# A change to a kernel

A Trainium2 kernel in raw Bass. Each change is traced through the code before it is run; then its result is given, and at the end why.

## The inputs

From the reference program:

~~~python
kernel_name = 'mk_early_fusion_d1_tok_img768_r4_c3cc66'
~~~

The reference program's inputs, by name, type and shape:

~~~text
x: float32 [8, 3, 512, 192]
txt: float32 [8, 32, 192]
L0_tok_freq_bands: float32 [6]
L0_tok_W: float32 [192, 6912]
L0_attn_w_qkv: float32 [12, 3, 192, 64]
L0_attn_w_o: float32 [768, 192]
L0_ffn_phi: float32 [4, 256, 192]
L0_ffn_w1: float32 [4, 192, 768]
L0_ffn_b1: float32 [4, 768]
L0_ffn_w2: float32 [4, 768, 192]
L0_ffn_b2: float32 [4, 192]
~~~

## The kernel

This version passes the check below. Parts that the changes do not touch are left out, as marked.

~~~python
from contextlib import ExitStack
import concourse.bass as bass
from concourse import mybir
F32 = mybir.dt.float32
F32R = mybir.dt.float32r
ACT = mybir.ActivationFunctionType
ALU = mybir.AluOpType
AXX = mybir.AxisListType.X
AXXY = mybir.AxisListType.XY
P = 128
NB, NX, NT, D = 8, 512, 32, 192
N = NX + NT
TQ = [128, 128, 128, 128, 32]
NTILE = len(TQ)
HALF = N // 2
D1 = D - P
BANDS = 6
CH = 5
NKU = (CH - 1) * 2 * BANDS + BANDS
EPS = 1e-5
MAGIC = 12582912.0
TWO_PI = 6.2831845
HALF_PI = 1.5707963
NH, HD = 12, 64
NP = NH // 2
NE, NS, FH = 4, 256, 768
ES = NE * NS
NM = ES // P
FM = FH // P
class Tally:
    def __init__(self, sem, per):
        self.sem, self.per = sem, per
    def start(self, eng, ahead=0):
        if self.per > ahead:
            eng.sem_inc(self.sem, self.per - ahead)
    def wait(self, eng, it, k):
        eng.wait_ge(self.sem, it * self.per + (self.per + k))
def tok_phase(nc, sem, h, aps):
    x_d, w_d, f_d, txt_d = aps
    NU = CH * 3
    SLOTS = 3
# ... lines 42 to 44 left out
    with ExitStack() as ctx:
        def sb(name, shape, dt=F32):
            return ctx.enter_context(nc.sbuf_tensor(name, shape, dt))
# ... lines 48 to 56 left out
        acc = [ctx.enter_context(nc.psum_tensor(f"tok_acc{t}", [P, 512], F32)) for t in range(4)]
# ... lines 58 to 73 left out
        def _(sp):
            for c in range(CH):
                x_in[c].start(sp)
            sp.dma_start(freq[:, :], f_d).then_inc(f_in, 16)
            for c in range(CH):
                sp.dma_start(x[:, c, :], x_d[0, c]).then_inc(x_in[c].sem, 16)
            sp.dma_start(w[:, :, :].rearrange("p k n -> p (k n)"), w_d).then_inc(w_in, 16)
            sp.dma_start(h[0:NT, NTILE - 1:NB * NTILE:NTILE, :],
                         txt_d.rearrange("b n d -> n b d")).then_inc(txt_in, 16)
            with sp.Fori(0, NB - 1) as b:
                for c in range(CH):
                    src = x_d[bass.ds(b + 1, 1), c].rearrange("o p n -> (o p) n")
                    x_used.wait(sp, b, c + 1)
                    sp.dma_start(x[:, c, :], src).then_inc(x_in[c].sem, 16)
            sp.wait_ge(w_in, 16)
            sp.wait_ge(txt_in, 16)
        @block.vector
        def _(dve):
            for s in (x_used, shifted_ok, whole_ok, turn_ok, abs_ok):
                s.start(dve)
            dve.memset(sc[0:D1, 0:1], TWO_PI)
            dve.memset(sc[D1:P, 0:1], -TWO_PI)
            dve.memset(sc[0:D1, 1:2], 0.0)
            dve.memset(sc[D1:P, 1:2], HALF_PI)
            dve.memset(sc[:, 2:3], HALF_PI).then_inc(const_ok, 1)
            dve.wait_ge(f_in, 16)
            with dve.Fori(0, NB) as b:
                for u in range(NU):
                    c, jp, s = u // 3, u % 3, u % SLOTS
                    if jp == 0:
                        x_in[c].wait(dve, b, 16)
                    turn_ok.wait(dve, b, 2 * u)
                    for jj in range(2):
                        j = 2 * jp + jj
                        dve.tensor_scalar(shifted[:, jj, :], x[:, c, :], freq[:, j:j + 1], MAGIC,
                                          ALU.mult, ALU.add).then_inc(shifted_ok.sem, 1)
                    shifted_ok.wait(dve, b, 2 * u + 2)
                    dve.tensor_scalar(whole[:, :, :], shifted[:, :, :], MAGIC, None,
                                      ALU.subtract).then_inc(whole_ok.sem, 1)
                    whole_ok.wait(dve, b, u + 1)
                    prev = u - SLOTS
                    feat_ok.wait(dve, b, made[prev + 1] if prev >= 0 else made[prev + NU + 1] - made[-1])
                    for jj in range(2):
                        j = 2 * jp + jj
                        dve.scalar_tensor_tensor(turn[:, s, jj, :], x[:, c, :], freq[:, j:j + 1],
                                                 whole[:, jj, :], ALU.mult,
                                                 ALU.subtract).then_inc(turn_ok.sem, 1)
                    turn_ok.wait(dve, b, 2 * u + 2)
                    if c < CH - 1:
                        dve.scalar_tensor_tensor(absturn[:, s, :, :], turn[:, s, :, :], -1.0, turn[:, s, :, :],
                                                 ALU.mult, ALU.max).then_inc(abs_ok.sem, 1)
                    else:
                        dve.scalar_tensor_tensor(turn[D1:P, s, :, :], turn[D1:P, s, :, :], -1.0,
                                                 turn[D1:P, s, :, :], ALU.mult,
                                                 ALU.max).then_inc(abs_ok.sem, 1)
                    if jp == 2:
                        dve.sem_inc(x_used.sem, 1)
        @block.scalar
        def _(act):
            feat_ok.start(act)
            acc_out.start(act)
            act.wait_ge(const_ok, 1)
            with act.Fori(0, NB) as b:
                for u in range(NU):
                    c, s = u // 3, u % SLOTS
                    feat_used.wait(act, b, u - SLOTS + 1)
                    if c < CH - 1:
                        turn_ok.wait(act, b, 2 * u + 2)
                        act.activation(feat[:, s, 0, :, :], turn[:, s, :, :], ACT.Sin,
                                       scale=TWO_PI).then_inc(feat_ok.sem, 1)
                        abs_ok.wait(act, b, u + 1)
                        act.activation(feat[:, s, 1, :, :], absturn[:, s, :, :], ACT.Sin, bias=sc[:, 2:3],
                                       scale=-TWO_PI).then_inc(feat_ok.sem, 1)
                    else:
                        abs_ok.wait(act, b, u + 1)
                        act.activation(feat[:, s, 0, :, :], turn[:, s, :, :], ACT.Sin, bias=sc[:, 1:2],
                                       scale=sc[:, 0:1]).then_inc(feat_ok.sem, 1)
                for t in range(4):
                    if t < 3:
                        acc_ok.wait(act, b, t + 1)
                    else:
                        feat_used.wait(act, b, NU)
                    act.activation(h[:, bass.ds(b * NTILE + t, 1), :].rearrange("p o d -> p (o d)"),
                                   acc[t][:, 0:D], ACT.Copy).then_inc(acc_out.sem, 1)
        @block.tensor
        def _(pe):
            feat_used.start(pe)
            acc_ok.start(pe)
            pe.wait_ge(w_in, 16)
            with pe.Fori(0, NB) as b:
                k = 0
                for u in range(NU):
                    c, s = u // 3, u % SLOTS
                    for kind in range(2 if c < CH - 1 else 1):
                        feat_ok.wait(pe, b, made[u] + kind + 1)
                        for jj in range(2):
                            for t in range(4):
                                if k == 0:
                                    acc_out.wait(pe, b, t - 3)
                                last = pe.matmul(acc[t][:, 0:D], feat[:, s, kind, jj, t * P:(t + 1) * P],
                                                 w[:, k, :], start=(k == 0), stop=(k == NKU - 1))
                                if k == NKU - 1 and t < 3:
                                    last.then_inc(acc_ok.sem, 1)
                            k += 1
                    last.then_inc(feat_used.sem, 1)
def rows_of(h, batch, t, c0=0, c1=D):
    rows = h[0:TQ[t], bass.ds(batch * NTILE + t, 1), c0:c1]
    return rows.rearrange("p o d -> p (o d)")
class LayerNorm:
    def __init__(self, sem, name, h, hn, stats, mv, rstd):
        self.h, self.hn, self.stats, self.mv, self.rstd = h, hn, stats, mv, rstd
        self.pieces = [(0, D, 0)] + ([(P, D, D)] if hn.shape[2] > D else [])
        self.stats_ok = Tally(sem(name + "_stats"), NTILE)
        self.mv_ok = Tally(sem(name + "_mv"), NTILE)
        self.rstd_ok = Tally(sem(name + "_rstd"), 2)
        self.hn_ok = Tally(sem(name + "_hn"), NTILE)
        self.taken = sem(name + "_taken")
    def start(self, dve, ahead):
        for s in (self.stats_ok, self.mv_ok, self.hn_ok):
            s.start(dve, s.per if ahead else 0)
    def sums(self, dve, batch, t):
        dve.bn_stats(self.stats[0:TQ[t], t, :], rows_of(self.h, batch, t)).then_inc(self.stats_ok.sem, 1)
    def moments(self, dve, it, t):
        self.stats_ok.wait(dve, it, t + 1)
        take_wait(dve, self.taken)
        dve.bn_aggr(self.mv[0:TQ[t], t, :], self.stats[0:TQ[t], t, :]).then_inc(self.mv_ok.sem, 1)
    def scale(self, pool, it):
        self.mv_ok.wait(pool, it, NTILE)
        take_wait(pool, self.taken)
        pool.tensor_scalar(self.rstd[:, 0, :], self.mv[:, :, 1], EPS, None, ALU.add).then_inc(self.rstd_ok.sem, 1)
        self.rstd_ok.wait(pool, it, 1)
        pool.tensor_tensor(self.rstd[:, 1, :], self.rstd[:, 0, :], self.rstd[:, 2, :],
                           ALU.pow).then_inc(self.rstd_ok.sem, 1)
    def apply(self, dve, it, batch, t):
        self.rstd_ok.wait(dve, it, 2)
        for c0, c1, o in self.pieces:
            last = dve.tensor_scalar(self.hn[0:TQ[t], t, o:o + c1 - c0], rows_of(self.h, batch, t, c0, c1),
                                     self.mv[0:TQ[t], t, 0:1], self.rstd[0:TQ[t], 1, t:t + 1],
                                     ALU.subtract, ALU.mult)
        last.then_inc(self.hn_ok.sem, 1)
    def whole(self, dve, it, batch):
        for t in range(NTILE):
            self.sums(dve, batch, t)
        for t in range(NTILE):
            self.moments(dve, it, t)
        for t in range(NTILE):
            self.apply(dve, it, batch, t)
def ahead(it):
    return isinstance(it, int)
def take_wait(eng, taken):
    eng.sem_inc(taken, 1)
def attn_order():
    steps = []
    for n in range(NH + 2):
        old, older = 0 <= n - 1 < NH, 0 <= n - 2 < NH
        for i in range(NTILE):
            if i == 1 and older:
                steps.append(("PV", n - 2, 4))
            if n < NH:
                steps.append(("S", n, i))
            if n == 0:
                steps.append(("V", i))
            if old:
                steps += [("T", n - 1, u) for u in {0: [], 1: [0, 1], 2: [2], 3: [3], 4: [4, 5]}[i]]
            if i == 0 and older:
                steps += [("PV", n - 2, 2), ("PV", n - 2, 3)]
            if i >= 3 and old:
                steps.append(("PV", n - 1, i - 3))
            if i == (0 if n % 2 else 2) and n // 2 + 1 < NP:
                steps.append(("QK", n // 2 + 1, n % 2))
            if i in (2, 3) and n == 10:
                steps.append(("TR", i - 2))
            if i in (2, 3) and n == 11:
                steps.append(("QK", 0, i - 2))
            if i == 3 and older:
                steps.append(("Y", n - 2))
            if n in (6, 7, 8):
                steps.append((("LS", "LM", "LA")[n - 6], i))
    return steps
def swapped(steps, first, second):
    out, at = [], None
    for s in steps:
        if s[0] == first and at is not None:
            out.insert(at, s)
            at += 1
        else:
            out.append(s)
            at = len(out) - 1 if s[0] == second else None
    return out
def attn_phase(nc, sem, h, aps):
    w0_d, w1_d, wo_d = aps
    W3 = 3 * NH * HD
    steps = attn_order()
    slot_of = {s: i for i, s in enumerate(x for x in steps if x[0] in ("TR", "QK", "S", "Y"))}
    bank_of = {s: i for i, s in enumerate(x for x in steps if x[0] in ("T", "Y"))}
    slot_users = list(slot_of)
    act_steps = swapped(steps, "T", "S")
    PRO = [("TR", 0), ("TR", 1), ("QK", 0, 0), ("QK", 0, 1)]
    qk_index = {s: i for i, s in enumerate(x for x in steps if x[0] == "QK")}
    NSLOT, NBANK = len(slot_of), len(bank_of)
    with ExitStack() as ctx:
        def sb(name, shape, dt=F32):
            return ctx.enter_context(nc.sbuf_tensor(name, shape, dt))
        def ps(name, shape):
            return ctx.enter_context(nc.psum_tensor(name, shape, F32))
        ident = sb("at_ident", [P, P])
        hn = sb("at_hn", [P, NTILE, 2 * P])
        stats = sb("at_stats", [P, NTILE, 6])
        mv = sb("at_mv", [P, NTILE, 2])
        rstd = sb("at_rstd", [P, 3, NTILE])
        x0h, x0l, x1s = (sb(n, [P, N], F32R) for n in ("at_x0h", "at_x0l", "at_x1s"))
        w0h, w0l, w1h = (sb(n, [P, W3], F32R) for n in ("at_w0h", "at_w0l", "at_w1h"))
        w1l = sb("at_w1l", [D1, W3], F32R)
        woh, wol = (sb(n, [P, NH, D], F32R) for n in ("at_woh", "at_wol"))
        qk_h = sb("at_qk_h", [P, 2, N], F32R)
        q_l = sb("at_q_l", [P, N], F32R)
        k_l = sb("at_k_l", [P, 2, N], F32R)
        q_s = sb("at_q_s", [P, 2, 2, N], F32R)
        k_s = sb("at_k_s", [P, 2, 2, N], F32R)
        v_s = sb("at_v_s", [P, NTILE, NH, 2 * HD], F32R)
        prob = sb("at_prob", [P, 2, NTILE, N])
        pt_h, pt_l = (sb(n, [P, NTILE, N], F32R) for n in ("at_pt_h", "at_pt_l"))
        o_h, o_l = (sb(n, [P, N], F32R) for n in ("at_o_h", "at_o_l"))
        negmax, rowsum, rinv = (sb(n, [P, NH, NTILE]) for n in ("at_negmax", "at_rowsum", "at_rinv"))
        slots = [ps(f"at_slot{i}", [P, 2, 512]) for i in range(2)]
        banks = [ps(f"at_bank{i}", [P, 512]) for i in range(2)]
        o_ps = ps("at_o", [P, 2, 512])
        stage = prob[:, :, :, :].rearrange("p a t n -> p (a t n)")
        w_in = [sem(f"at_w_in{i}") for i in range(3)]
        ident_ok = sem("at_ident_ok")
        w_hi, w_lo, w_sent = sem("at_w_hi"), sem("at_w_lo"), sem("at_const")
        ln = LayerNorm(sem, "at_ln", h, hn, stats, mv, rstd)
        slot_full = Tally(sem("at_slot_full"), NSLOT)
        bank_full = Tally(sem("at_bank_full"), NBANK)
        o_full = Tally(sem("at_o_full"), NH)
        v_full = Tally(sem("at_v_full"), NTILE)
        tr_h, tr_l = Tally(sem("at_tr_h"), 2), Tally(sem("at_tr_l"), 2)
        v_h, v_l = Tally(sem("at_v_h"), NTILE), Tally(sem("at_v_l"), NTILE)
        proj_h, proj_l = Tally(sem("at_proj_h"), NH), Tally(sem("at_proj_l"), NH)
        stacked = [Tally(sem(f"at_stacked{i}"), NP // 2 * 128) for i in range(2)]
        max_ok = Tally(sem("at_max_ok"), NH * NTILE)
        exp_ok = Tally(sem("at_exp_ok"), NH * NTILE)
        ptr_h, ptr_l = Tally(sem("at_ptr_h"), NH * 6), Tally(sem("at_ptr_l"), NH * 6)
        out_h, out_l = Tally(sem("at_out_h"), NH), Tally(sem("at_out_l"), NH)
        rinv_ok = Tally(sem("at_rinv_ok"), NH)
        added = Tally(sem("at_added"), 2 * NH)
        taken = sem("at_taken")
        pro_full = sem("at_pro_full")
        block = ctx.enter_context(nc.Block())
        def stack_count(p):
            return (p + 1) // 2 * 128
        def pair_before(p):
            return (p - 1) % NP
        def full_wait(eng, it, step):
            if ahead(it):
                eng.wait_ge(pro_full, PRO.index(step) + 1)
            else:
                slot_full.wait(eng, it, slot_of[step] + 1)
        def transposed(dst, k, i):
            bank = banks[k % 2]
            if i == 0:
                return [(dst[:, 0:4, NX:N], bank[:, 0:P].rearrange("p (t n) -> p t n", n=NT)),
                        (dst[0:NT, 4, NX:N], bank[0:NT, P:P + NT])]
            kw = TQ[i - 1]
            return [(dst[0:kw, i - 1, 0:NX], bank[0:kw, :])]
        def slot_view(k, tq, width):
            return slots[k % 2][0:tq, :, 0:width]
        def v_halves(t):
            return [o_ps[:, a, :] for a in range(2)] if t % 2 == 0 else [banks[a][:, :] for a in range(2)]
        def wait_slot_free(eng, b, k):
            for back in range(1, NSLOT + 1):
                if (k - back) % NSLOT % 2 == k % 2:
                    break
            unit = slot_users[(k - back) % NSLOT]
            kind = unit[0]
            tally, count = {
                "TR": lambda: (tr_l, unit[1] + 1),
                "QK": lambda: (proj_l, qk_index[unit] + 1),
                "S": lambda: (exp_ok, unit[1] * NTILE + unit[2] + 1),
                "Y": lambda: (added, 2 * unit[1] + 1),
            }[kind]()
            tally.wait(eng, b, count - (tally.per if k < back else 0))
        def wait_bank_free(eng, b, k):
            prev = (k - 2) % NBANK
            unit = list(bank_of)[prev]
            if unit[0] == "T":
                ptr_l.wait(eng, b, unit[1] * 6 + unit[2] + 1 - (ptr_l.per if k < 2 else 0))
            else:
                added.wait(eng, b, 2 * unit[1] + 2 - (added.per if k < 2 else 0))
        @block.sync
        def _(sp):
            stacked[0].start(sp, 128)
            stacked[1].start(sp)
            sp.dma_start(stage[:, 0:W3], w0_d).then_inc(w_in[0], 16)
            sp.dma_start(stage[:, W3:2 * W3], w1_d).then_inc(w_in[1], 16)
            sp.wait_ge(w_lo, 2)
            sp.dma_start(stage[:, 0:NH * D], wo_d).then_inc(w_in[2], 16)
            def stack(it, p):
                s = stacked[p % 2].sem
                a, z = slice(0, HD), slice(HD, P)
                proj_l.wait(sp, it, qk_index[("QK", p, 0)] + 1)
                for dst, src in ((q_s[a, p % 2, 0], qk_h[a, 0]), (q_s[z, p % 2, 0], q_l[a]),
                                 (q_s[z, p % 2, 1], qk_h[z, 0]), (q_s[a, p % 2, 1], q_l[z])):
                    sp.dma_start(dst.bitcast(F32), src.bitcast(F32)).then_inc(s, 16)
                proj_h.wait(sp, it, qk_index[("QK", p, 1)] + 1)
                for dst, src in ((k_s[a, p % 2, 0], qk_h[a, 1]), (k_s[z, p % 2, 0], qk_h[a, 1]),
                                 (k_s[z, p % 2, 1], qk_h[z, 1]), (k_s[a, p % 2, 1], qk_h[z, 1])):
                    sp.dma_start(dst.bitcast(F32), src.bitcast(F32)).then_inc(s, 16)
            stack(-1, 0)
            with sp.Fori(0, NB) as b:
                for p in [*range(1, NP), 0]:
                    stack(b, p)
            sp.wait_ge(stacked[0].sem, (NB + 1) * stacked[0].per)
        @block.gpsimd
        def _(pool):
            ln.rstd_ok.start(pool, 2)
            pool.memset(ident[:, :], 0.0).then_inc(ident_ok, 1)
            pool.memset(rstd[:, :, :], -0.5).then_inc(ident_ok, 1)
            pool.memset(mv[:, :, :], 1.0).then_inc(ident_ok, 1)
            pool.memset(rowsum[:, :, :], 1.0).then_inc(ident_ok, 1)
            pool.wait_ge(ident_ok, 4)
            pool.affine_select(out=ident[:, :], in_=ident[:, :], compare_op=ALU.not_equal, fill=1.0, base=0,
                               pattern=[[-1, P]], channel_multiplier=1).then_inc(ident_ok, 1)
            ln.scale(pool, -1)
            with pool.Fori(0, NB) as b:
                ln.scale(pool, b)
        @block.scalar
        def _(act):
            for s in (v_h, exp_ok, ptr_h, out_h):
                s.start(act)
            tr_h.start(act, 2)
            proj_h.start(act, 2)
            act.wait_ge(w_in[0], 16)
            act.activation(w0h[:, :], stage[:, 0:W3], ACT.Copy).then_inc(w_hi, 1)
            act.wait_ge(w_in[1], 16)
            act.activation(w1h[:, :], stage[:, W3:2 * W3], ACT.Copy).then_inc(w_hi, 1)
            act.wait_ge(w_in[2], 16)
            act.activation(woh[:, :, :].rearrange("p h d -> p (h d)"), stage[:, 0:NH * D],
                           ACT.Copy).then_inc(w_hi, 1)
            act.wait_ge(ident_ok, 5)
            act.wait_ge(w_lo, 3)
            def run(order, b):
                for step in order:
                    kind = step[0]
                    if kind == "TR":
                        full_wait(act, b, step)
                        src = slots[slot_of[step] % 2][:, :, :].rearrange("p a n -> p (a n)")[:, 0:N]
                        act.activation((x1s if step[1] else x0h)[:, :], src, ACT.Copy).then_inc(tr_h.sem, 1)
                    elif kind == "V":
                        t = step[1]
                        v_full.wait(act, b, t + 1)
                        for a in range(2):
                            src = v_halves(t)[a][0:TQ[t], 0:6 * HD].rearrange("p (h n) -> p h n", n=HD)
                            last = act.activation(v_s[0:TQ[t], t, 6 * a:6 * a + 6, 0:HD], src, ACT.Copy)
                        last.then_inc(v_h.sem, 1)
                    elif kind == "QK":
                        p, m = step[1:]
                        full_wait(act, b, step)
                        if not ahead(b):
                            stacked[pair_before(p) % 2].wait(act, b, stack_count(pair_before(p)))
                        act.activation(qk_h[:, m, :].rearrange("p (a n) -> p a n", a=2), slot_view(slot_of[step], P, HALF),
                                       ACT.Copy, scale=(0.125 if m == 0 else 1.0)).then_inc(proj_h.sem, 1)
                    elif kind == "S":
                        n, i = step[1:]
                        tq = TQ[i]
                        max_ok.wait(act, b, n * NTILE + i + 1)
                        act.activation(prob[0:tq, n % 2, i, :].rearrange("p (a n) -> p a n", a=2),
                                       slot_view(slot_of[step], tq, HALF), ACT.Exp, bias=negmax[0:tq, n, i:i + 1],
                                       accum_out=rowsum[0:tq, n, i:i + 1]).then_inc(exp_ok.sem, 1)
                    elif kind == "T":
                        n, i = step[1:]
                        bank_full.wait(act, b, bank_of[step] + 1)
                        for dst, src in transposed(pt_h, bank_of[step], i):
                            last = act.activation(dst, src, ACT.Copy)
                        last.then_inc(ptr_h.sem, 1)
                    elif kind == "PV" and step[2] == NTILE - 1:
                        o_full.wait(act, b, step[1] + 1)
                        act.activation(o_h[:, :].rearrange("p (a n) -> p a n", a=2), o_ps[:, :, 0:HALF],
                                       ACT.Copy).then_inc(out_h.sem, 1)
            run([s for s in PRO], -1)
            with act.Fori(0, NB) as b:
                run(act_steps, b)
        @block.vector
        def _(dve):
            for s in (v_l, max_ok, ptr_l, out_l, rinv_ok, added):
                s.start(dve)
            ln.start(dve, True)
            tr_l.start(dve, 2)
            proj_l.start(dve, 2)
            dve.wait_ge(w_hi, 1)
            dve.tensor_tensor(w0l[:, :], stage[:, 0:W3], w0h[:, :].bitcast(F32), ALU.subtract).then_inc(w_lo, 1)
            dve.wait_ge(w_hi, 2)
            dve.tensor_tensor(w1l[:, :], stage[0:D1, W3:2 * W3], w1h[0:D1, :].bitcast(F32),
                              ALU.subtract).then_inc(w_lo, 1)
            dve.wait_ge(w_hi, 3)
# ... lines 469 to 472 left out
            def run(order, b):
                for step in order:
# ... lines 475 to 493 left out
                    elif kind == "V":
                        t = step[1]
                        v_h.wait(dve, b, t + 1)
                        for a in range(2):
                            src = v_halves(t)[a][0:TQ[t], 0:6 * HD].rearrange("p (h n) -> p h n", n=HD)
# ... lines 499 to 502 left out
                    elif kind == "QK":
# ... lines 504 to 506 left out
                        dve.scalar_tensor_tensor(low, slot_view(slot_of[step], P, HALF), (1.0 if m else 0.125),
                                                 qk_h[:, m, :].rearrange("p (a n) -> p a n", a=2).bitcast(F32),
                                                 ALU.mult, ALU.subtract).then_inc(proj_l.sem, 1)
                    elif kind == "S":
                        n, i = step[1:]
                        tq = TQ[i]
                        full_wait(dve, b, step)
                        dve.tensor_reduce(negmax[0:tq, n, i:i + 1], slot_view(slot_of[step], tq, HALF), AXXY,
                                          ALU.max, negate=True).then_inc(max_ok.sem, 1)
                    elif kind == "T":
                        n, i = step[1:]
                        ptr_h.wait(dve, b, n * 6 + i + 1)
                        for (dst, src), (high, _) in zip(transposed(pt_l, bank_of[step], i),
                                                         transposed(pt_h, bank_of[step], i)):
                            last = dve.tensor_tensor(dst, src, high.bitcast(F32), ALU.subtract)
                        last.then_inc(ptr_l.sem, 1)
                        if i == 0:
                            exp_ok.wait(dve, b, (n + 1) * NTILE)
                            dve.reciprocal(rinv[:, n, :], rowsum[:, n, :]).then_inc(rinv_ok.sem, 1)
                    elif kind == "PV" and step[2] == NTILE - 1:
                        out_h.wait(dve, b, step[1] + 1)
                        dve.tensor_tensor(o_l[:, :].rearrange("p (a n) -> p a n", a=2), o_ps[:, :, 0:HALF],
                                          o_h[:, :].rearrange("p (a n) -> p a n", a=2).bitcast(F32),
                                          ALU.subtract).then_inc(out_l.sem, 1)
                    elif kind == "Y":
                        n = step[1]
                        rinv_ok.wait(dve, b, n + 1)
                        added.wait(dve, b, 2 * n)
                        full_wait(dve, b, step)
                        for t, tq in enumerate(TQ):
                            if t < 4:
                                src = slots[slot_of[step] % 2][0:tq, t // 2, (t % 2) * D:(t % 2 + 1) * D]
                            else:
                                bank_full.wait(dve, b, bank_of[step] + 1)
                                src = banks[bank_of[step] % 2][0:tq, 0:D]
                            row = rows_of(h, b, t)
                            last = dve.scalar_tensor_tensor(row, src, rinv[0:tq, n, t:t + 1], row, ALU.mult, ALU.add)
                            if t >= 3:
                                last.then_inc(added.sem, 1)
            ln.whole(dve, -1, 0)
            run(PRO, -1)
            with dve.Fori(0, NB) as b:
                run(steps, b)
        @block.tensor
        def _(pe):
            for s in (slot_full, bank_full, o_full, v_full):
                s.start(pe)
            pe.wait_ge(w_lo, 3)
            pe.wait_ge(ident_ok, 5)
            def run(order, b):
                for step in order:
                    kind = step[0]
                    done = slot_full.sem if not ahead(b) else pro_full
                    if step in slot_of:
                        slot = slots[slot_of[step] % 2]
                        if not ahead(b):
                            wait_slot_free(pe, b, slot_of[step])
                        elif PRO.index(step) == 1:
                            tr_l.wait(pe, b, 1)
                        elif PRO.index(step) == 3:
                            proj_l.wait(pe, b, qk_index[step])
                    if kind == "TR":
                        m = step[1]
                        ln.hn_ok.wait(pe, b, NTILE)
                        take_wait(pe, taken)
                        flat = slot[:, :, :].rearrange("p a n -> p (a n)")
                        for t, tq in enumerate(TQ):
                            last = pe.transpose(flat[:, t * P:t * P + tq], hn[0:tq, t, m * P:(m + 1) * P],
                                                ident[0:tq, 0:tq])
                        last.then_inc(done, 1)
                    elif kind == "V":
                        t = step[1]
                        if t == 0:
                            tr_l.wait(pe, b, 0)
                            out_l.wait(pe, b, 0)
                        elif t == 1:
                            ptr_l.wait(pe, b, 0)
                            added.wait(pe, b, 0)
                        else:
                            v_l.wait(pe, b, t - 1)
                        rows = slice(t * P, t * P + TQ[t])
                        for a in range(2):
                            cols = slice(2 * NH * HD + a * 6 * HD, 2 * NH * HD + (a + 1) * 6 * HD)
                            terms = [(x0h[:, rows], w0h[:, cols]), (x0l[:, rows], w0h[:, cols]),
                                     (x0h[:, rows], w0l[:, cols]), (x1s[:, rows], w1h[:, cols]),
                                     (x1s[0:D1, rows], w1l[:, cols])]
                            for j, (lhs, rhs) in enumerate(terms):
                                last = pe.matmul(v_halves(t)[a][0:TQ[t], 0:6 * HD], lhs, rhs,
                                                 start=(j == 0), stop=(j == 4))
                        last.then_inc(v_full.sem, 1)
                    elif kind == "QK":
                        p, m = step[1:]
                        if p == 0:
# ... lines 600 to 623 left out
                    elif kind == "T":
# ... lines 625 to 627 left out
                        if k == 0:
                            v_l.wait(pe, b, NTILE)
                        exp_ok.wait(pe, b, (n + 1) * NTILE)
                        take_wait(pe, taken)
                        bank = banks[k % 2]
                        if i == 0:
# ... lines 634 to 636 left out
                        else:
                            kw = TQ[i - 1]
                            for t in range(4):
                                last = pe.transpose(bank[0:kw, t * P:(t + 1) * P],
                                                    prob[:, n % 2, t, (i - 1) * P:(i - 1) * P + kw], ident[:, :])
                        last.then_inc(bank_full.sem, 1)
                    elif kind == "PV":
                        n, t = step[1:]
# ... lines 645 to 657 left out
                    elif kind == "Y":
                        n = step[1]
                        out_l.wait(pe, b, n + 1)
                        for t, tq in enumerate(TQ):
                            if t < 4:
                                dst = slot[0:tq, t // 2, (t % 2) * D:(t % 2 + 1) * D]
                            else:
                                wait_bank_free(pe, b, bank_of[step])
                                dst = banks[bank_of[step] % 2][0:tq, 0:D]
                            rows = slice(t * P, t * P + tq)
                            for j, (lhs, rhs) in enumerate(((o_h, woh), (o_l, woh), (o_h, wol))):
                                last = pe.matmul(dst, lhs[:, rows], rhs[:, n, :], start=(j == 0), stop=(j == 2))
                            if t == 3:
                                last.then_inc(done, 1)
                        last.then_inc(bank_full.sem, 1)
            run(PRO, -1)
            with pe.Fori(0, NB) as b:
                run(steps, b)
def ffn_order():
    order = [("L", t) for t in range(NTILE)] + [("LT", m) for m in range(NM)]
    order += [("CT", 0), ("CT", 1)] + [("DT", t) for t in range(NTILE)] + [("CT", m) for m in (2, 3, 4)]
    order += [("SL", 0), ("SL", 1)] + [("CT", m) for m in (5, 6, 7)]
    for e in range(NE):
        order += [("H", e, 0), ("H", e, 1)] + ([("Y", e - 1)] if e else [])
    return order + [("TR", 0), ("TR", 1), ("Y", NE - 1)] + [("O", t) for t in range(NTILE)]
def ffn_phase(nc, sem, h, aps):
    phi0_d, phi1_d, w1a_d, w1b_d, b1_d, w2_d, b2_d, out_d = aps
    order = ffn_order()
    NU = len(order)
    at = {u: i for i, u in enumerate(order)}
# ... lines 688 to 695 left out
    with ExitStack() as ctx:
        def sb(name, shape, dt=F32):
            return ctx.enter_context(nc.sbuf_tensor(name, shape, dt))
# ... lines 699 to 718 left out
        slots = [ctx.enter_context(nc.psum_tensor(f"ff_slot{i}", [P, 1024], F32)) for i in range(4)]
# ... lines 720 to 726 left out
        taken = sem("ff_taken")
        pro_full = sem("ff_pro_full")
        ln = LayerNorm(sem, "ff_ln", h, hn, stats, mv, rstd)
# ... lines 730 to 747 left out
        def inverse(dve, b, m):
            disp_exp.wait(dve, b, m + 1)
            dve.reciprocal(rd[:, m:m + 1], sumd[:, m:m + 1]).then_inc(rd_ok.sem, 1)
        def normalise(eng, b, m):
            rd_ok.wait(eng, b, m + 1)
            take_wait(eng, ln.taken if m % 2 else taken)
            eng.tensor_scalar(disp[:, m, :], disp[:, m, :], rd[:, m:m + 1], None,
                              ALU.mult).then_inc((odd_ok if m % 2 else even_ok).sem, 1)
        def released(u):
            return {
                "TR": lambda: (tr_l, u[1] + 1),
                "L": lambda: (comb_ok, u[1] + 1),
                "LT": lambda: (disp_exp, u[1] + 1),
                "CT": lambda: (ct_out, u[1] + 1),
                "DT": lambda: (dt_out, u[1] + 1),
                "SL": lambda: (sl_l, u[1] + 1),
                "H": lambda: (hid_ok, 2 * u[1] + u[2] + 1),
                "Y": lambda: (y_ok, u[1] + 1),
                "O": lambda: (fin_ok, u[1] + 1),
            }[u[0]]()
        def slot(u):
            return slots[place[u]]
        def full_wait(eng, it, u):
            if ahead(it):
                eng.wait_ge(pro_full, u[1] + 1)
            else:
                full.wait(eng, it, at[u] + 1)
        def slot_free(pe, b, u):
            if ahead(b):
                return
            k, back = at[u], 1
            while place[order[(k - back) % NU]] != place[u]:
                back += 1
            unit = order[(k - back) % NU]
            if (u[0], unit[0]) in (("SL", "DT"), ("H", "SL"), ("Y", "H"), ("CT", "L")) or (
                    unit == ("Y", NE - 1)):
                return
            tally, count = released(unit)
            tally.wait(pe, b, count - (tally.per if k < back else 0))
        def parts_of(e, m):
            ms, ss = slice(m * P, (m + 1) * P), slice(e * NS, (e + 1) * NS)
            return ((w0h[:, e, ms], s0h[:, ss]), (w0l[:, e, ms], s0h[:, ss]), (w0h[:, e, ms], s0l[:, ss]),
                    (w1s[:, e, ms], s1h[:, ss]), (w1s[0:D1, e, ms], s1l[:, ss]))
        @block.sync
        def _(sp):
            sp.dma_start(stage_phi0, phi0_d).then_inc(phi_in, 16)
            sp.dma_start(stage_phi1, phi1_d).then_inc(phi_in, 16)
            sp.dma_start(stage_w0, w1a_d).then_inc(w1_in, 16)
            sp.dma_start(stage_w1, w1b_d).then_inc(w1_in, 16)
            sp.dma_start(b1[:, :], b1_d).then_inc(b_in, 16)
            sp.dma_start(b2[:, :, :].rearrange("p e d -> p (e d)"), b2_d).then_inc(b_in, 16)
            sp.dma_start(w2[:, :, :, :].rearrange("p e m d -> p (e m d)"), w2_d).then_inc(w2_in, 16)
            sent.start(sp)
            with sp.Fori(0, NB) as b:
                main = out_d[bass.ds(b, 1), 0:NX, :].rearrange("o (t p) d -> p (o t) d", p=P)
                tail = out_d[bass.ds(b, 1), NX:N, :].rearrange("o n d -> (o n) d")
                rows = h[:, bass.ds(b * NTILE, NTILE - 1), :]
                last = rows_of(h, b, NTILE - 1)
                fin_ok.wait(sp, b, NTILE)
                take_wait(sp, taken)
                sp.dma_start(main, rows).then_inc(sent.sem, 16)
                sp.dma_start(tail, last).then_inc(sent.sem, 16)
            sp.wait_ge(sent.sem, (NB + 1) * 32)
        @block.gpsimd
        def _(pool):
            ln.rstd_ok.start(pool, 2)
            pool.memset(ident[:, :], 0.0).then_inc(const_ok, 1)
            pool.memset(rstd[:, :, :], -0.5).then_inc(const_ok, 1)
            pool.memset(mv[:, :, :], 1.0).then_inc(const_ok, 1)
            pool.memset(sumc[:, :], 1.0).then_inc(const_ok, 1)
            pool.wait_ge(const_ok, 4)
            pool.affine_select(out=ident[:, :], in_=ident[:, :], compare_op=ALU.not_equal, fill=1.0, base=0,
                               pattern=[[-1, P]], channel_multiplier=1).then_inc(const_ok, 1)
            ln.scale(pool, -1)
            odd_ok.start(pool)
            with pool.Fori(0, NB) as b:
                for m in range(1, NM, 2):
                    normalise(pool, b, m)
                ln.scale(pool, b)
        @block.scalar
        def _(act):
            for s in (logit_out, comb_ok, disp_exp, dt_out, sl_h, hid_ok):
                s.start(act)
            tr_h.start(act, 2)
            act.wait_ge(phi_in, 32)
            act.activation(phi0h[:, :], stage_phi0, ACT.Copy).then_inc(w_hi, 1)
            act.activation(phi1s[:, :], stage_phi1, ACT.Copy).then_inc(w_hi, 1)
            act.wait_ge(w1_in, 32)
            act.activation(w0h[:, :, :].rearrange("p e m -> p (e m)"), stage_w0, ACT.Copy).then_inc(w_hi, 1)
            act.activation(w1s[:, :, :].rearrange("p e m -> p (e m)"), stage_w1, ACT.Copy).then_inc(w_hi, 1)
            def high(b, u):
                full_wait(act, b, u)
                act.activation((x1h if u[1] else x0h)[:, :], slot(u)[:, 0:N], ACT.Copy).then_inc(tr_h.sem, 1)
            high(-1, ("TR", 0))
            high(-1, ("TR", 1))
            act.wait_ge(w_lo, 4)
            act.wait_ge(b_in, 32)
            with act.Fori(0, NB) as b:
                for u in order:
                    kind = u[0]
                    if kind == "TR":
                        high(b, u)
                    elif kind == "L":
                        t, tq = u[1], TQ[u[1]]
                        maxc.wait(act, b, t + 1)
                        act.activation(logit[0:tq, t, :], slot(u)[0:tq, :], ACT.Copy).then_inc(logit_out.sem, 1)
                        act.activation(comb[0:tq, t, :], slot(u)[0:tq, :], ACT.Exp, bias=nmc[0:tq, t:t + 1],
                                       accum_out=sumc[0:tq, t:t + 1]).then_inc(comb_ok.sem, 1)
                    elif kind == "LT":
                        m = u[1]
                        maxd.wait(act, b, m + 1)
                        act.activation(disp[:, m, :], slot(u)[:, 0:N], ACT.Exp, bias=nmd[:, m:m + 1],
                                       accum_out=sumd[:, m:m + 1]).then_inc(disp_exp.sem, 1)
                    elif kind == "DT":
                        t, tq = u[1], TQ[u[1]]
                        full.wait(act, b, at[u] + 1)
                        act.activation(logit[0:tq, t, :], slot(u)[0:tq, :], ACT.Copy).then_inc(dt_out.sem, 1)
                    elif kind == "SL":
                        full.wait(act, b, at[u] + 1)
                        act.activation((s1h if u[1] else s0h)[:, :], slot(u)[:, :], ACT.Copy).then_inc(sl_h.sem, 1)
                    elif kind == "H":
                        e, part = u[1:]
                        full.wait(act, b, at[u] + 1)
                        ms = range(4) if part == 0 else range(4, FM)
                        for m in ms:
                            last = act.activation(hid[:, e % 2, m, :], slot(u)[:, (m - ms[0]) * NS:(m - ms[0] + 1) * NS],
                                                  ACT.Gelu_apprx_tanh, bias=b1[:, e * FM + m:e * FM + m + 1])
                        last.then_inc(hid_ok.sem, 1)
        @block.vector
        def _(dve):
# ... lines 878 to 893 left out
            def low(b, u):
                dst, hi = ((x0l, x0h), (x1l, x1h))[u[1]]
                rows = dst.shape[0]
                tr_h.wait(dve, b, u[1] + 1)
                dve.tensor_tensor(dst[:, :], slot(u)[0:rows, 0:N], hi[0:rows, :].bitcast(F32),
                                  ALU.subtract).then_inc(tr_l.sem, 1)
# ... lines 900 to 902 left out
            with dve.Fori(0, NB) as b:
                following = (b + 1) % NB
                for u in order:
# ... lines 906 to 908 left out
                    elif kind == "L":
                        t, tq = u[1], TQ[u[1]]
                        full.wait(dve, b, at[u] + 1)
                        dve.tensor_reduce(nmc[0:tq, t:t + 1], slot(u)[0:tq, :], AXX, ALU.max,
                                          negate=True).then_inc(maxc.sem, 1)
                    elif kind == "LT":
                        m = u[1]
                        full.wait(dve, b, at[u] + 1)
                        dve.tensor_reduce(nmd[:, m:m + 1], slot(u)[:, 0:N], AXX, ALU.max,
                                          negate=True).then_inc(maxd.sem, 1)
# ... lines 919 to 923 left out
                    elif kind == "CT":
                        m = u[1]
                        if m >= 2:
                            full.wait(dve, b, at[u] + 1)
                            dve.tensor_copy(disp[:, m, :], slot(u)[:, 0:N]).then_inc(ct_out.sem, 1)
                    elif kind == "DT" and u[1] == NTILE - 1:
# ... lines 930 to 967 left out
            def product(out, parts):
                for i, (a, z) in enumerate(parts):
                    last = pe.matmul(out, a, z, start=(i == 0), stop=(i == len(parts) - 1))
                return last
            def transposes(b, u):
                m, out = u[1], slot(u)
                ln.hn_ok.wait(pe, b, NTILE)
                take_wait(pe, taken)
                for t, tq in enumerate(TQ):
                    last = pe.transpose(out[:, t * P:t * P + tq], hn[0:tq, t, m * P:(m + 1) * P], ident[0:tq, 0:tq])
                return last
            def logit_transposes(u, tiles):
                for t in tiles:
                    last = pe.transpose(slot(u)[:, t * P:t * P + TQ[t]], logit[0:TQ[t], t, u[1] * P:(u[1] + 1) * P],
                                        ident[0:TQ[t], 0:TQ[t]])
                return last
# ... lines 984 to 1064 left out
def early_fusion_kernel(nc, x_d, txt_d, f_d, wtok_d, w0_d, w1_d, wo_d,
                        phi0_d, phi1_d, w1a_d, w1b_d, b1_d, w2_d, b2_d, out_d):
    with ExitStack() as ctx:
        def sem(name):
            return ctx.enter_context(nc.semaphore(name))
        h = ctx.enter_context(nc.sbuf_tensor("h", [P, NB * NTILE, D], F32))
        tok_phase(nc, sem, h, (x_d, wtok_d, f_d, txt_d))
        attn_phase(nc, sem, h, (w0_d, w1_d, wo_d))
        ffn_phase(nc, sem, h, (phi0_d, phi1_d, w1a_d, w1b_d, b1_d, w2_d, b2_d, out_d))
# ... lines 1074 to 1098 left out
def kernel(x, txt, L0_tok_freq_bands, L0_tok_W, L0_attn_w_qkv, L0_attn_w_o, L0_ffn_phi, L0_ffn_w1,
# ... lines 1100 to 1107 left out
    for name, a in laid_out(*given).items():
        arrays[f"in_{name}_dram"] = a
        args.append(nc.dram_tensor(f"in_{name}_dram", a.shape, mybir.dt.from_np(a.dtype), kind="ExternalInput").ap())
    args.append(nc.dram_tensor("out_0_dram", (NB, N, D), F32, kind="ExternalOutput").ap())
# ... lines 1112 to 1115 left out
~~~

## The check

Each version is built for the chip and then run in the instruction-level simulator with its race detector on. The run must end, and the outputs must be finite and agree with the reference within bounds. A version can fail by a data race, a semaphore race, a deadlock, NaN or inf, wrong values, a read of memory that it has not written, or a refusal by the build. The simulator fills memory that was never written with NaN and refuses most reads of bytes that still belong to an earlier tile.

## Change 1, to the kernel above

~~~diff
--- before.py
+++ after.py
@@ -222,52 +222,49 @@
     return isinstance(it, int)
 def take_wait(eng, taken):
     eng.sem_inc(taken, 1)
-def attn_order():
+ATTN_STAGES = {
+    "tensor": ("S0 p2 p3 S1 T0 T1 p4 S2 T2 Q S3 T3 P0 Y S4 T4 T5 P1",
+               "S0 p2 p3 Q S1 T0 T1 p4 S2 T2 S3 T3 P0 Y S4 T4 T5 P1"),
+    "scalar": ("S0 T0 T1 p4 S1 T2 S2 Q T3 S3 Y T4 T5 S4",
+               "S0 Q T0 T1 p4 S1 T2 S2 T3 S3 Y T4 T5 S4"),
+    "vector": ("S0 S1 T0 T1 p4 S2 T2 Q S3 T3 Y S4 T4 T5",
+               "S0 Q S1 T0 T1 p4 S2 T2 S3 T3 Y S4 T4 T5"),
+}
+def attn_order(engine):
     steps = []
     for n in range(NH + 2):
-        old, older = 0 <= n - 1 < NH, 0 <= n - 2 < NH
-        for i in range(NTILE):
-            if i == 1 and older:
-                steps.append(("PV", n - 2, 4))
-            if n < NH:
-                steps.append(("S", n, i))
-            if n == 0:
+        tile = -1
+        for token in ATTN_STAGES[engine][n % 2].split():
+            name, i = token[0], int(token[1:] or 0)
+            if name == "S":
+                if tile >= 0:
+                    steps += extra_steps(n, tile)
+                tile = i
+            head = n - {"S": 0, "T": 1, "P": 1, "p": 2, "Y": 2, "Q": 0}[name]
+            if name == "Q":
+                if n // 2 + 1 < NP:
+                    steps.append(("QK", n // 2 + 1, n % 2))
+            elif 0 <= head < NH:
+                steps.append(("Y", head) if name == "Y" else ({"p": "PV", "P": "PV"}.get(name, name), head, i))
+            if name == "S" and n == 0:
                 steps.append(("V", i))
-            if old:
-                steps += [("T", n - 1, u) for u in {0: [], 1: [0, 1], 2: [2], 3: [3], 4: [4, 5]}[i]]
-            if i == 0 and older:
-                steps += [("PV", n - 2, 2), ("PV", n - 2, 3)]
-            if i >= 3 and old:
-                steps.append(("PV", n - 1, i - 3))
-            if i == (0 if n % 2 else 2) and n // 2 + 1 < NP:
-                steps.append(("QK", n // 2 + 1, n % 2))
-            if i in (2, 3) and n == 10:
-                steps.append(("TR", i - 2))
-            if i in (2, 3) and n == 11:
-                steps.append(("QK", 0, i - 2))
-            if i == 3 and older:
-                steps.append(("Y", n - 2))
-            if n in (6, 7, 8):
-                steps.append((("LS", "LM", "LA")[n - 6], i))
+        steps += extra_steps(n, tile)
     return steps
-def swapped(steps, first, second):
-    out, at = [], None
-    for s in steps:
-        if s[0] == first and at is not None:
-            out.insert(at, s)
-            at += 1
-        else:
-            out.append(s)
-            at = len(out) - 1 if s[0] == second else None
-    return out
+def extra_steps(n, i):
+    if n in (6, 7, 8):
+        return [(("LS", "LM", "LA")[n - 6], i)]
+    if n == 10 and i in (2, 3):
+        return [("TR", i - 2)]
+    if n == 11 and i in (2, 3):
+        return [("QK", 0, i - 2)]
+    return []
 def attn_phase(nc, sem, h, aps):
     w0_d, w1_d, wo_d = aps
     W3 = 3 * NH * HD
-    steps = attn_order()
+    steps, act_steps, dve_steps = (attn_order(engine) for engine in ("tensor", "scalar", "vector"))
     slot_of = {s: i for i, s in enumerate(x for x in steps if x[0] in ("TR", "QK", "S", "Y"))}
     bank_of = {s: i for i, s in enumerate(x for x in steps if x[0] in ("T", "Y"))}
     slot_users = list(slot_of)
-    act_steps = swapped(steps, "T", "S")
     PRO = [("TR", 0), ("TR", 1), ("QK", 0, 0), ("QK", 0, 1)]
     qk_index = {s: i for i, s in enumerate(x for x in steps if x[0] == "QK")}
     NSLOT, NBANK = len(slot_of), len(bank_of)
@@ -295,6 +292,7 @@
         pt_h, pt_l = (sb(n, [P, NTILE, N], F32R) for n in ("at_pt_h", "at_pt_l"))
         o_h, o_l = (sb(n, [P, N], F32R) for n in ("at_o_h", "at_o_l"))
         negmax, rowsum, rinv = (sb(n, [P, NH, NTILE]) for n in ("at_negmax", "at_rowsum", "at_rinv"))
+        scaled = sb("at_scaled", [P, 2, NTILE - 2, D])
         slots = [ps(f"at_slot{i}", [P, 2, 512]) for i in range(2)]
         banks = [ps(f"at_bank{i}", [P, 512]) for i in range(2)]
         o_ps = ps("at_o", [P, 2, 512])
@@ -316,7 +314,8 @@
         ptr_h, ptr_l = Tally(sem("at_ptr_h"), NH * 6), Tally(sem("at_ptr_l"), NH * 6)
         out_h, out_l = Tally(sem("at_out_h"), NH), Tally(sem("at_out_l"), NH)
         rinv_ok = Tally(sem("at_rinv_ok"), NH)
-        added = Tally(sem("at_added"), 2 * NH)
+        added, scaled_ok, pool_added = Tally(sem("at_added"), NH), Tally(sem("at_scaled_ok"), 2 * NH), Tally(
+            sem("at_pool_added"), 3 * NH)
         taken = sem("at_taken")
         pro_full = sem("at_pro_full")
         block = ctx.enter_context(nc.Block())
@@ -350,8 +349,10 @@
                 "TR": lambda: (tr_l, unit[1] + 1),
                 "QK": lambda: (proj_l, qk_index[unit] + 1),
                 "S": lambda: (exp_ok, unit[1] * NTILE + unit[2] + 1),
-                "Y": lambda: (added, 2 * unit[1] + 1),
+                "Y": lambda: (added, unit[1] + 1),
             }[kind]()
+            if kind == "Y":
+                scaled_ok.wait(eng, b, 2 * unit[1] + 1 - (scaled_ok.per if k < back else 0))
             tally.wait(eng, b, count - (tally.per if k < back else 0))
         def wait_bank_free(eng, b, k):
             prev = (k - 2) % NBANK
@@ -359,7 +360,7 @@
             if unit[0] == "T":
                 ptr_l.wait(eng, b, unit[1] * 6 + unit[2] + 1 - (ptr_l.per if k < 2 else 0))
             else:
-                added.wait(eng, b, 2 * unit[1] + 2 - (added.per if k < 2 else 0))
+                scaled_ok.wait(eng, b, 2 * unit[1] + 2 - (scaled_ok.per if k < 2 else 0))
         @block.sync
         def _(sp):
             stacked[0].start(sp, 128)
@@ -395,11 +396,22 @@
             pool.affine_select(out=ident[:, :], in_=ident[:, :], compare_op=ALU.not_equal, fill=1.0, base=0,
                                pattern=[[-1, P]], channel_multiplier=1).then_inc(ident_ok, 1)
             ln.scale(pool, -1)
+            pool_added.start(pool)
             with pool.Fori(0, NB) as b:
-                ln.scale(pool, b)
+                for n in range(NH):
+                    if n == 6:
+                        ln.scale(pool, b)
+                    for t in range(2, NTILE):
+                        pool_added.wait(pool, b, 3 * (n - 1) + t - 1)
+                        if t != 3:
+                            scaled_ok.wait(pool, b, 2 * n + 1 + t // 4)
+                        take_wait(pool, ln.taken)
+                        row = rows_of(h, b, t)
+                        pool.tensor_tensor(row, scaled[0:TQ[t], n % 2, t - 2, :], row,
+                                           ALU.add).then_inc(pool_added.sem, 1)
         @block.scalar
         def _(act):
-            for s in (v_h, exp_ok, ptr_h, out_h):
+            for s in (v_h, exp_ok, ptr_h, out_h, scaled_ok):
                 s.start(act)
             tr_h.start(act, 2)
             proj_h.start(act, 2)
@@ -450,6 +462,23 @@
                         o_full.wait(act, b, step[1] + 1)
                         act.activation(o_h[:, :].rearrange("p (a n) -> p a n", a=2), o_ps[:, :, 0:HALF],
                                        ACT.Copy).then_inc(out_h.sem, 1)
+                    elif kind == "Y":
+                        n = step[1]
+                        rinv_ok.wait(act, b, n + 1)
+                        pool_added.wait(act, b, 3 * (n - 1))
+                        for t in range(2, NTILE):
+                            if t == 2:
+                                full_wait(act, b, step)
+                                src = slots[slot_of[step] % 2][0:TQ[t], 1, 0:D]
+                            elif t == 3:
+                                src = slots[slot_of[step] % 2][0:TQ[t], 1, D:2 * D]
+                            else:
+                                bank_full.wait(act, b, bank_of[step] + 1)
+                                src = banks[bank_of[step] % 2][0:TQ[t], 0:D]
+                            last = act.activation(scaled[0:TQ[t], n % 2, t - 2, :], src, ACT.Copy,
+                                                  scale=rinv[0:TQ[t], n, t:t + 1])
+                            if t >= 3:
+                                last.then_inc(scaled_ok.sem, 1)
             run([s for s in PRO], -1)
             with act.Fori(0, NB) as b:
                 run(act_steps, b)
@@ -531,22 +560,17 @@
                     elif kind == "Y":
                         n = step[1]
                         rinv_ok.wait(dve, b, n + 1)
-                        added.wait(dve, b, 2 * n)
+                        added.wait(dve, b, n)
                         full_wait(dve, b, step)
-                        for t, tq in enumerate(TQ):
-                            if t < 4:
-                                src = slots[slot_of[step] % 2][0:tq, t // 2, (t % 2) * D:(t % 2 + 1) * D]
-                            else:
-                                bank_full.wait(dve, b, bank_of[step] + 1)
-                                src = banks[bank_of[step] % 2][0:tq, 0:D]
+                        for t in range(2):
                             row = rows_of(h, b, t)
-                            last = dve.scalar_tensor_tensor(row, src, rinv[0:tq, n, t:t + 1], row, ALU.mult, ALU.add)
-                            if t >= 3:
-                                last.then_inc(added.sem, 1)
+                            last = dve.scalar_tensor_tensor(row, slots[slot_of[step] % 2][:, 0, t * D:(t + 1) * D],
+                                                            rinv[:, n, t:t + 1], row, ALU.mult, ALU.add)
+                        last.then_inc(added.sem, 1)
             ln.whole(dve, -1, 0)
             run(PRO, -1)
             with dve.Fori(0, NB) as b:
-                run(steps, b)
+                run(dve_steps, b)
         @block.tensor
         def _(pe):
             for s in (slot_full, bank_full, o_full, v_full):
@@ -581,7 +605,7 @@
                             out_l.wait(pe, b, 0)
                         elif t == 1:
                             ptr_l.wait(pe, b, 0)
-                            added.wait(pe, b, 0)
+                            scaled_ok.wait(pe, b, 0)
                         else:
                             v_l.wait(pe, b, t - 1)
                         rows = slice(t * P, t * P + TQ[t])
~~~

### Trace

1. Hunks in order.
- `attn_order(engine)` replaces one order plus `swapped`. It yields separate orders for PE, ACT and DVE, and `extra_steps` carries LS/LM/LA, TR and QK 0. `slot_of` and `bank_of` come from the PE order.
- New SBUF `scaled`, [P, 2, 3, 192] fp32.
- `added` now counts NH. New `scaled_ok` (24) and `pool_added` (36).
- `wait_slot_free` and `wait_bank_free` use `scaled_ok`.
- Pool adds rows t = 2..4 to `h`, and `ln.scale` moves to n == 6.
- ACT gains a "Y" branch. DVE "Y" shrinks to t = 0, 1 and runs `dve_steps`.
- PE V step 1 waits `scaled_ok` instead of `added`.

2. PE order, old against new, for a middle stage n = 2. Old:
- i=0: S(2,0), PV(0,2), PV(0,3).
- i=1: PV(0,4), S(2,1), T(1,0), T(1,1).
- i=2: S(2,2), T(1,2), QK.
- i=3: S, T3, PV(1,0), Y(0).
- i=4: S, T4, T5, PV(1,1).

New: `"S0 p2 p3 S1 T0 T1 p4 S2 T2 Q S3 T3 P0 Y S4 T4 T5 P1"` gives S(2,0), PV(0,2), PV(0,3), S(2,1), T(1,0), T(1,1), PV(0,4), S(2,2) and so on. The real reordering is that PV(n-2, 4) now follows T(n-1, 0) and T(n-1, 1). The odd template has the same move.

3. Does anything rely on PV(n-2,4) coming before T(n-1,0)? `pt_h, pt_l` are `[P, NTILE, N]`, with no head index, so one copy serves every head. For i == 0, `transposed` gives `dst[:, 0:4, NX:N]` and `(dst[0:NT, 4, NX:N], bank[0:NT, P:P + NT])`. For i = 1..5 it gives `dst[0:kw, i - 1, 0:NX]`. The middle index is therefore the key tile and the last is the query. T(1,0) writes columns 512:544 of all five key tiles, tile 4 included. T(1,1) writes only tile 0, columns 0:512.

4. What does PV(0,4) read? Its matmul lines are left out. The step index runs over the five key tiles, step 4 is the one after which `o_full` is awaited, and `o_ps[:, :, 0:HALF]` holds all 544 queries in two halves. The attention product for head 0 needs key tile 4 for all 544 queries, and the only store for that is `pt_h/pt_l[0:32, 4, 0:544]`. Columns 512:544 are exactly what T(1,0) overwrites.

5. Who holds back the ACT write? The ACT "T" branch is printed whole: `bank_full.wait(act, b, bank_of[step] + 1)`, then the copies into `pt_h`. There is no wait on PV or `o_full`. In the old order `bank_full` for T(1,0) was raised after PV(0,4) on PE, and since matmuls complete in program order, as the Trainium skill states in its TensorE page, that increment also proved the PV reads finished. In the new order it is raised before PV(0,4) starts. ACT's order `S0 T0 T1 p4` makes its own `o_full.wait` come after T0, so that wait does not help either.

6. Could another wait order the two? ACT T(1,0) follows S(2,0), which waits `max_ok` from DVE, which waits `slot_full` from PE S(2,0); that is earlier than PV(0,4). DVE T(1,0) waits only `ptr_h` and then writes `pt_l[0:NT, 4, NX:N]`, equally unguarded. On the PE side, a hidden wait inside PV could at most delay the read until after the copy. That would remove the race only by making head 0 read head 1's probabilities, which is wrong values. A natural wait there, on `ptr_l` for T(0,5), is met already in stage 1. The access is unordered from the first iteration, n = 2.

7. Do T0's other tiles also collide? Tiles 0..3 of head n-2 are read by PV(n-2,0) and PV(n-2,1) in stage n-1, and by `p2 p3` ahead of T0 on PE. Those are covered by `bank_full`. Only tile 4 is exposed, by 32 partitions × 32 columns in each of `pt_h` and `pt_l`.

8. Deadlock across the three orders? Even stage, PE slot users: S0 S1 S2 Q S3 Y S4, two slots. S2 needs exp of S0, Q needs S1, S3 needs S2, Y needs Q's `proj_l`, S4 needs S3. ACT runs S0, T0, T1, p4, S1, T2, S2, Q, T3, S3, Y, T4, T5, S4. Of this stage's slot users, T0, T1 and p4 on PE need only S1 written before them, whose slot is freed by earlier units. T2 on PE follows S2, which needs S0 only. Odd: S0 Q S1 S2 S3 Y S4; S2 needs Q, S3 needs S1, Y needs S2, and ACT keeps that sequence. Banks: T3, Y, T4, T5 each wait two users back; T5 waits Y through `scaled_ok` 2n+2, which ACT raises before T4. No cycle appears.

9. Pool chain. Row t at head n waits `3 * (n - 1) + t - 1`: n=0,t=2 gives -2 (with `start` covering it), n=1,t=2 gives 1, n=11,t=4 gives 33, each being that row's previous add. `scaled_ok` is awaited at 2n+1 for t=2 (t=3 follows it), and 2n+2 for t=4, matching ACT's increments at t=3 and t=4. ACT waits `pool_added` 3(n-1) before rewriting parity n%2, so heads up to n-2 are added. At n == 6 `ln.scale` waits LM in DVE stage 7; the preceding Pool work needs Y(5), also stage 7; ACT Y(8) in stage 10 needs head 6. LA in stage 8 needs `rstd_ok`, with no loop back. This closes.

10. Bank sharing in Y: DVE reads `[:, 0, ...]`, ACT reads `[.., 1, ...]` of a [P, 2, 512] fp32 slot, so two different 2 KiB banks. ACT alone reads the t=4 bank. PE reuse of the slot waits both `added` and `scaled_ok`. Pool touches only `scaled` and `h` in SBUF. These are legal.

11. `rinv[:, n, :]` is rewritten by DVE after `exp_ok` for head n of the next trip, raised by ACT after its earlier Y in strict FIFO order. V step 1 needs only the banks released, and `scaled_ok` 0 covers the last Y. `scaled` adds 2·3·192·4 = 4608 bytes per partition.

12. Weighing: the semaphore bookkeeping of the split Y holds. The moved `p4` removes the only order between PE reading `pt_h/pt_l` key tile 4 for head n-2 and ACT/DVE writing its tail columns for head n-1. The first meeting is head 0 against head 1 in the first batch, and it exists on every schedule. Wrong values would be the secondary symptom. The forecast is a data race on SBUF, with the reservation that the PV lines are not printed.

Verdict before the run: it fails with a data race (chance of passing: 8 in 100).

### Result

The version failed with a data race.

~~~text
RaceCondition: Single-core race (core 0)
WRITE(at_pt_h) without proper synchronization with prior op READ(at_pt_h) which is PE instruction #1929, but this WRITE is only synchronized with PE instructions through #1922.
Prior Instruction I-3603 :  PE Matmult out=[dt.float32@at_o_set+512:[[1024, 128], [1, 272]]] in=[dt.float32r@at_pt_h_set+2448:[[2720, 32], [1, 272]], dt.float32r@at_v_s_set+6144:[[7680, 32], [1, 128]]] start_tensor_calc=False stop_tensor_calc=False tile_size=(32, 128) tile_position=(0, 0) 
Current Instruction I-1526 : ACT Activation out=[dt.float32r@at_pt_h_set+2688:[[2720, 32], [1, 32]]] in=[dt.float32@at_bank0_set+128:[[512, 32], [1, 32]], 0, 1, 0] func=ActivationFunctionType.Copy  update:S[at_ptr_h]++1
~~~

## Trying a fix

Steps 3 to 5 found it. `at_pt_h` +2688 is 4·544+512: tile 4, columns 512:544. The PE read, +2448 for 272, covers columns 272:544. ACT holds PE through #1922; the read is #1929. The repair must put `p4` before `T0` in both tensor strings.

~~~diff
--- before.py
+++ after.py
@@ -224,6 +224,6 @@
     eng.sem_inc(taken, 1)
 ATTN_STAGES = {
-    "tensor": ("S0 p2 p3 S1 T0 T1 p4 S2 T2 Q S3 T3 P0 Y S4 T4 T5 P1",
-               "S0 p2 p3 Q S1 T0 T1 p4 S2 T2 S3 T3 P0 Y S4 T4 T5 P1"),
+    "tensor": ("S0 p2 p3 S1 p4 T0 T1 S2 T2 Q S3 T3 P0 Y S4 T4 T5 P1",
+               "S0 p2 p3 Q S1 p4 T0 T1 S2 T2 S3 T3 P0 Y S4 T4 T5 P1"),
     "scalar": ("S0 T0 T1 p4 S1 T2 S2 Q T3 S3 Y T4 T5 S4",
                "S0 Q T0 T1 p4 S1 T2 S2 T3 S3 Y T4 T5 S4"),
~~~

With `p4` ahead of `T0`, `bank_full` of T(n-1, 0) again proves that PE has read key tile 4, for `pt_h` and, through `ptr_h`, for `pt_l`. Slot and bank orders stay the same. ACT and DVE reach `p4` after `T1`, before `P0` likely needs `out_l`, so no cycle appears. The left-out PV waits and the untested Pool adds are the remaining risk; a pass is likely. Chance of passing: 87 in 100.

The patched version passed the check.

The pass confirms the move of `p4` and the split Y as far as the check goes; the patched version was not run on a chip. The patch cures the fault. It gives up issuing T0 and T1 ahead of `p4` on PE. "must" is too strong: moving `p4` before `T0` in both scalar strings would also order the copy, provided that `o_full` is raised after the last PV matmul of the head, which lies in left-out lines; this is untried. That `P0` needs `out_l` is a guess at left-out lines.

## Why change 1 failed

A refill of a single-buffered operand has to be ordered after its last reader. Here `bank_full` gives that order only if the reading PV precedes the transpose on PE, since the Trainium skill's TensorE page has matmuls complete in program order. Before the change, `("PV", n - 2, 4)` at `i == 1` did so. The old ACT order, `swapped(steps, "T", "S")`, also had that PV step and its `o_full.wait` ahead of T0; the change moved `p4` behind T0 there too, so both orders were lost. A chip is exposed too: the engines run independently and ACT may overwrite probabilities before PE reads them (not run).

The trace in hindsight. The forecast was right. Steps 3 to 5 decided it. Step 12 is wrong to call the order through PE "the only order": before the change ACT's `o_full.wait` also came ahead of T0, and the new scalar strings gave that up as well.

Step 4 inferred the PV read from left-out lines; the message bears it out. Step 6's "natural wait" on `ptr_l` was a guess. The `pt_l` overlap in steps 6 and 7 is not named by the message.

Steps 2 and 8 cover ordinary stages only. TR(1) in stage 10 and QK(0, 1) in stage 11 now follow Y on PE, where they preceded it before; neither step looked. The patched version keeps that placement and the split Y, so the doubts about deadlock and the Pool chain are settled as far as the check goes.

To carry over. When a reordering moves a reader of a single-buffered operand, check that some wait still orders each refill after that read, for example a wait on a semaphore whose increment is attached to the reading matmul or to a later matmul or transpose on the same queue.
